# A change to a kernel

A Trainium2 kernel in Tile. Each change is traced through the code before it is run; then its result is given, and at the end why.

## The inputs

The reference program's inputs, by name, type and shape:

~~~text
x: float32 [32, 512, 256]
adj: float32 [512, 512]
L0_gnn_W1: float32 [512, 256]
L0_gnn_b1: float32 [256]
L0_gnn_W2: float32 [256, 1]
L0_gnn_b2: float32 [1]
L0_gnn_Wa: float32 [256, 256]
L0_gnn_ba: float32 [256]
L0_gnn_Wm: float32 [256, 256]
L0_gnn_bm: float32 [256]
L0_gnn_beta1: float32 []
L0_gnn_beta2: float32 []
L0_gnn_beta3: float32 []
L1_gnn_W: float32 [256, 256]
L1_gnn_b: float32 [256]
L2_gnn_W1: float32 [256, 256]
L2_gnn_W2: float32 [256]
L2_gnn_b2: float32 [1]
L2_gnn_bias2: float32 [256]
L3_gnn_W1: float32 [512, 256]
L3_gnn_b1: float32 [256]
L3_gnn_W2: float32 [256, 1]
L3_gnn_b2: float32 [1]
L3_gnn_Wa: float32 [256, 256]
L3_gnn_ba: float32 [256]
L3_gnn_Wm: float32 [256, 256]
L3_gnn_bm: float32 [256]
L3_gnn_beta1: float32 []
L3_gnn_beta2: float32 []
L3_gnn_beta3: float32 []
~~~

## The kernel

This version passes the check below. Parts that the changes do not touch are left out, as marked.

~~~python
from contextlib import ExitStack
import concourse.bass as bass
import concourse.tile as tile
from concourse import mybir
from concourse.masks import make_identity
from concourse._compat import with_exitstack
F32 = mybir.dt.float32
BF16 = mybir.dt.bfloat16
I32 = mybir.dt.int32
AF = mybir.ActivationFunctionType
ALU = mybir.AluOpType
AX = mybir.AxisListType
PSUM = bass.MemoryType.PSUM
P = 128
N = 512
D = 256
NC = N // P
# ... lines 18 to 23 stand in the diff
LINES = PANELS * P
LEAD = 3
LEAD_AT_ENDS = 5
TAIL = 6
CELLS = HALF * N
ITEMS = NC * OWN + 2 * PANELS
SPARE = NC // 2 * OWN * P + LINES
GROUP = NB * D
HELD = 8
def mm(nc, out, pairs):
    for n, (lhsT, rhs) in enumerate(pairs):
        nc.tensor.matmul(out, lhsT, rhs, start=(n == 0), stop=(n == len(pairs) - 1))
class Model:
    def __init__(self, ctx, tc, a):
        nc = self.nc = tc.nc
        self.tc, self.a = tc, a
        const = self.const = ctx.enter_context(tc.tile_pool(name="const", bufs=1))
        self.ident = const.tile([P, P], F32, name="ident")
        make_identity(nc, self.ident)
        self.adj = const.tile([P, NC, N], F32, name="adj")
        for c in range(NC):
            nc.sync.dma_start(self.adj[:, c, :], a["adj"][c * P : (c + 1) * P, :])
        self.g0, self.g3 = self.gnn_first("L0_gnn"), self.gnn_first("L3_gnn")
    def rest(self, temp, psum):
        at = 0
        def raw(shape):
            nonlocal at
            n = shape[-1] * (shape[1] if len(shape) == 3 else 1)
            t = temp[:, at : at + n]
            at += n
            return t.rearrange("p (c d) -> p c d", c=shape[1]) if len(shape) == 3 else t
        loads = [self.gnn_loads(w, raw) for w in (self.g0, self.g3)]
        self.others_loads(raw)
        yield
        for w, l in zip((self.g0, self.g3), loads):
            self.gnn_scaled(w, *l)
            yield
        yield from self.others(psum)
# ... lines 62 to 65 left out
    def load(self, name, shape, view, pool=None):
        t = (pool or self.const).tile(shape, F32, name=f"w_{name}")
# ... lines 68 to 73 left out
    def gnn_first(self, L):
# ... lines 75 to 78 left out
        w["W2bc"] = const.tile([P, D], F32, name=f"{L}_W2bc")
        nc.scalar.dma_start(w["W2bc"], a[f"{L}_W2"].rearrange("k o -> (k o)").partition_broadcast(P))
# ... lines 81 to 85 left out
        for key in ("Wa", "Wm"):
            w[key] = const.tile([P, DC, D], F32, name=f"{L}_{key}")
        return w
    def gnn_loads(self, w, raw):
# ... lines 90 to 93 left out
        for key, bias in (("Wa", "ba"), ("Wm", "bm")):
            nc.scalar.dma_start(w[key], a[f"{L}_{key}"].rearrange("(c p) e -> p c e", p=P))
# ... lines 96 to 98 left out
            nc.scalar.dma_start(bc, a[f"{L}_{bias}"].partition_broadcast(P))
            biases[key] = self.column(f"{L}_{bias}"), bc
# ... lines 101 to 112 left out
    def others_loads(self, raw):
        nc, a, const = self.nc, self.a, self.const
        self.b_1 = self.column("L1_gnn_b")
        self.w2 = self.column("L2_gnn_W2")
# ... lines 117 to 124 left out
    def others(self, psum):
# ... lines 126 to 134 left out
        for c in range(DC):
            pq = psum()[:, 0:1]
            mm(nc, pq, [(self.W1_2[:, r, c * P : (c + 1) * P], self.w2[:, r, :]) for r in range(DC)])
# ... lines 138 to 144 left out
class Counts:
    def __init__(self, ctx, m):
        nc, tc, const = m.nc, m.tc, m.const
        self.lines = const.tile([P, NC], F32, name="lines")
        self.diag = const.tile([P, NC], F32, name="diag")
        self.excess = const.tile([1, 1], I32, name="excess")
        with tc.tile_pool(name="c_sb", bufs=2) as sb, tc.tile_pool(name="c_ps", bufs=1, space=PSUM) as ps:
            ones = sb.tile([P, N], F32, name="c_ones", bufs=1)
            nc.vector.memset(ones, 1.0)
            count = sb.tile([P, NC], F32, name="count", bufs=1)
            there = sb.tile([P, NC], F32, name="c_there", bufs=1)
            for c in range(NC):
                cs, at = slice(c * P, (c + 1) * P), slice(c, c + 1)
                mask = sb.tile([P, N], F32, name="mask")
                nc.vector.scalar_tensor_tensor(
                    mask, m.adj[:, c, :], 0.0, ones, ALU.not_equal, ALU.mult, accum_out=count[:, at]
                )
                junk = sb.tile([P, P], F32, name="djunk")
                nc.vector.scalar_tensor_tensor(
                    junk, m.adj[:, c, cs], 1.0, m.ident, ALU.mult, ALU.mult, accum_out=self.diag[:, at]
                )
            nc.vector.tensor_scalar(there, self.diag, 0.0, None, ALU.not_equal)
            nc.vector.tensor_tensor(count, count, there, ALU.subtract)
            nc.vector.tensor_scalar(self.lines, count, float(-OWN), 0.0, ALU.add, ALU.max)
            pc = ps.tile([1, NC], F32, name="pc")
            nc.tensor.matmul(pc, ones[:, 0:1], self.lines, start=True, stop=True)
            half = sb.tile([1, 2], F32, name="half")
            nc.vector.tensor_reduce(half, pc.rearrange("p (h c) -> p h c", h=2), AX.X, ALU.add)
            most = sb.tile([1, 1], F32, name="most")
            nc.vector.tensor_reduce(most, half, AX.X, ALU.max)
            nc.vector.tensor_scalar(self.excess, most, float(-LINES), None, ALU.add)
# ... lines 176 to 179 left out
class Edges:
    def __init__(self, m, pool):
        nc = self.nc = m.nc
        self.m = m
        self.iu = pool.tile([P, 2 * PANELS], I32, name="iu")
        self.iv, self.cell = (pool.tile([P, ITEMS], I32, name=n) for n in ("iv", "cell"))
        self.value = pool.tile([P, ITEMS], F32, name="value")
        self.inode = pool.tile([P, 2 * PANELS], I32, name="inode")
        order = [item_of(0, j) for j in range(OWN // 2)]
        for lead, other in ((0, 2), (2, 1), (1, 3)):
            for j in range(OWN // 2):
                order += [item_of(lead, OWN // 2 + j), item_of(other, j)]
        tail = [panel_of(h, q) for h in range(2) for q in range(PANELS)]
        for j in range(OWN // 2):
            order.append(item_of(3, OWN // 2 + j))
            order += tail[j : j + 1]
        self.order = order
    def value_of(self, j):
        k = self.order.index(j)
        return self.value[:, k : k + 1]
    def half_of(self, j):
        return j // OWN // 2 if j < NC * OWN else (j - NC * OWN) // PANELS
    def build(self, counts, adjT, lists, psum, big, tmp):
# ... lines 203 to 214 left out
        before = fl[:, 0:P]
        nc.gpsimd.memset(before, 1.0)
        nc.gpsimd.affine_select(before, before, [[1, P]], ALU.is_gt, 0.0, 0, -1)
        line = fl[:, P : P + LINES]
        nc.gpsimd.iota(line, [[1, LINES]], 0, 0, allow_small_or_imprecise_dtypes=True)
# ... lines 220 to 223 left out
        step, halfstep = sheet(OWN), sheet(OWN)
        nc.gpsimd.iota(step, [[1, OWN]], 1, 0, allow_small_or_imprecise_dtypes=True)
# ... lines 226 to 229 left out
        spare = sheet(NC * OWN)
        nc.gpsimd.iota(
            spare, [[0, 2], [OWN * P, 2], [P, OWN]], CELLS, 1, allow_small_or_imprecise_dtypes=True
        )
        rows = []
        for _ in range(2):
            rows.append(big(F32, 2048).rearrange("p (c a v) -> p c a v", c=2, a=2))
        rows = [rows[c // 2][:, c % 2] for c in range(NC)]
        pb = psum()[:, 0:NC]
        base, end = sheet(NC), sheet(NC)
        for c in range(NC):
# ... lines 241 to 245 left out
            pairs = [(before, counts.lines[:, at])]
            if c % 2:
                pairs.append((ones[:, 0:P], counts.lines[:, c - 1 : c]))
            mm(nc, pb[:, at], pairs)
            nc.gpsimd.tensor_copy(rows[c][:, 1, :], m.adj[:, c, :])
            nc.gpsimd.tensor_tensor(rows[c][:, 1, cs], rows[c][:, 1, cs], off, ALU.mult)
            yield
        nc.vector.tensor_scalar(base, pb, float(-OWN), None, ALU.add)
        nc.vector.tensor_tensor(end, pb, counts.lines, ALU.add)
        bf2 = big(BF16, 4096)
        full = bf2[:, 0 : NC * LINES].rearrange("p (c s) -> p c s", c=NC)
        for c in (0, 2, 1, 3):
# ... lines 258 to 260 left out
            nc.vector.tensor_scalar(rows[c][:, 0, :], pr, base[:, at], None, ALU.add)
            nc.sync.dma_start(lists[c * P : (c + 1) * P, :], rows[c].rearrange("p a v -> p (a v)"))
            nc.gpsimd.tensor_scalar(full[:, c, :], line, end[:, at], None, ALU.is_ge)
            yield
        acc, v, there, t = (sheet(NC * OWN) for _ in range(4))
        for c in (0, 2, 1, 3):
            if c == 1:
# ... lines 268 to 273 left out
                u, node, slot, start, sp, vp, therep, tp = (sheet(2 * PANELS) for _ in range(8))
# ... lines 275 to 279 left out
                nc.vector.tensor_scalar(self.iu, node, 2.0, None, ALU.mult)
                nc.gpsimd.iota(slot, [[0, 2], [P, PANELS]], 0, 1, allow_small_or_imprecise_dtypes=True)
                nc.vector.tensor_scalar(start, u, float(N), None, ALU.mult)
                nc.vector.tensor_scalar(sp, slot, float(CELLS + NC // 2 * OWN * P), None, ALU.add)
# ... lines 284 to 286 left out
                two = tmp.tile([P, 2, 2 * N], F32, name="got", tag="eT")
                for k in range(2 * PANELS):
                    if k < 2:
                        gots.append(two[:, k, :])
                    else:
                        gots.append(tmp.tile([P, 2 * N], F32, name=f"got{k}", tag=("h1", "hT1")[k - 2]))
# ... lines 293 to 296 left out
            js = slice(c * OWN, (c + 1) * OWN)
            target, bias = sheet(OWN), sheet(OWN)
            nc.vector.tensor_scalar(target, step, base[:, at], None, ALU.add)
            nc.vector.tensor_scalar(bias, halfstep, base[:, at], None, ALU.add)
            for k in range(OWN):
                j = slice(c * OWN + k, c * OWN + k + 1)
                junk = bf2[:, 2048 + k % 2 * N :][:, 0:N]
                nc.vector.scalar_tensor_tensor(
                    junk,
                    rows[c][:, 0, :],
                    target[:, k : k + 1],
                    rows[c][:, 1, :],
                    ALU.is_equal,
                    ALU.mult,
                    accum_out=self.value_of(c * OWN + k),
                )
                junk = bf2[:, 3072 + k % 2 * N :][:, 0:N]
                nc.scalar.activation(
                    junk, rows[c][:, 0, :], AF.Sign, bias=bias[:, k : k + 1], scale=-1.0, accum_out=acc[:, j]
# ... lines 316 to 318 left out
            nc.vector.tensor_scalar(v[:, js], acc[:, js], 0.5, float(N // 2), ALU.mult, ALU.add)
            self.slots(js, v, there, t, row[:, at], spare)
            yield
        for k in range(2 * PANELS):
# ... lines 323 to 325 left out
            nc.vector.scalar_tensor_tensor(
                junk, rank, tp[:, at], adj, ALU.is_equal, ALU.mult, accum_out=self.value_of(NC * OWN + k)
# ... lines 328 to 330 left out
        self.slots(slice(NC * OWN, ITEMS), vp, therep, tp, start, sp, 0)
        yield
    def slots(self, js, v, there, t, start, spare, off=None):
        nc = self.nc
        at = js if off is None else slice(off, off + js.stop - js.start)
        v, there, t, spare = v[:, at], there[:, at], t[:, at], spare[:, at]
        nc.vector.tensor_scalar(there, v, float(N), None, ALU.is_lt)
        nc.vector.tensor_scalar(v, v, float(N - 1), None, ALU.min)
        nc.vector.tensor_scalar(self.iv[:, js], v, 2.0, 1.0, ALU.mult, ALU.add)
        if off is None:
            nc.vector.scalar_tensor_tensor(t, v, start, spare, ALU.add, ALU.subtract)
        else:
            nc.vector.tensor_tensor(t, v, start, ALU.add)
            nc.vector.tensor_tensor(t, t, spare, ALU.subtract)
# ... lines 345 to 356 stand in the diff
    def __init__(self, ctx, m, counts, xr, outr, B):
        self.m, self.nc, self.tc, self.counts = m, m.nc, m.tc, counts
        tc = m.tc
        self.xr, self.outr = xr, outr
# ... lines 361 to 367 stand in the diff
        self.xT, self.x2T = (self.dram.tile([B, P, DC, N], F32, name=n) for n in ("xT", "x2T"))
        self.e = Edges(m, pool("edges", 1))
        self.adjT = pool("adjT1", 1).tile([P, NC, N], F32, name="adjT")
        self.grp = pool("grp", 2)
        self.act, self.small, self.gath = pool("act", 1), pool("small", 2), pool("gath", 5)
        self.ps = pool("ps", 7, space=PSUM)
        self.ps_f1 = pool("ps_f1", 1, space=PSUM)
        self.later, self.bigs, self.given, self.marks = None, 0, None, {}
    def psum(self):
        return self.ps.tile([P, N], F32, name="pst", tag="pst")
    def weave(self, streams):
        order = []
        for k, (_, times, _) in enumerate(streams):
            order += [(at, k, j) for j, at in enumerate(times)]
        due, running = [], set()
        def run(k, j):
            g, times = streams[k][:2]
            room = next(g, None)
            if j == len(times) - 1:
                for _ in g:
                    raise AssertionError("more pieces than told")
            return room
        def fill(upto):
            while len(due) > upto:
                run(*due.pop(0))
        for _, k, j in sorted(order):
            kind, end = streams[k][2], len(streams[k][1]) - 1
            if kind == "fill":
                due.append((k, j))
                fill(HELD if running else 0)
# ... lines 398 to 400 left out
            elif j == 0 and kind != "free":
                fill(0)
# ... lines 403 to 405 left out
            if room and due:
                fill(len(due) - (1 if len(due) < HELD // 2 else 2))
            if kind == "main" and j == end:
                running.remove(k)
        fill(0)
# ... lines 411 to 414 left out
    def mark(self):
        for engine, names in self.marks.items():
            names.append(self.last_of(engine))
    def behind(self, ins):
        names = self.marks.setdefault(ins.ins.engine, [])
        if len(names) > 1 and names[-2]:
            order = mybir.DependencyInfo(mybir.DependencyClass.NoSync, mybir.DependencyReason.DATA)
            self.tc.add_manual_dep(ins.ins, names[-2], order, reason="behind the middle stage")
    def big(self, dtype, n, layer=None):
        self.bigs += 1
        if layer is None:
            layer = 3 if self.bigs <= NC else 0
        return self.act.tile([P, n], dtype, name="big", tag=f"SA{layer}", bufs=NC)
    def setup(self):
        for w in (self.m.g0, self.m.g3):
            self.nc.vector.tensor_scalar(w["nb2"], w["b2"], -1.0, None, ALU.mult)
        self.zero = self.act.tile([P, GROUP], F32, name="zero", tag="hWa3")
        self.nc.gpsimd.memset(self.zero, 0.0)
        edges = self.built = self.e.build(self.counts, self.adjT, self.lists, self.psum, self.big, self.act)
        for _ in range(NC):
            next(edges)
            yield
        self.rest = self.m.rest(self.big(F32, 2048), self.psum)
        next(self.rest)
        self.zeros(self.cells["0"])
        yield
        for _ in range(NC + 2 * (OWN // 2 + 1)):
# ... lines 442 to 455 stand in the diff
        yield from self.rest
    def turned(self, h, name, tag=None):
        nc = self.nc
        hT = self.act.tile([P, DC, N], F32, name=name, tag=tag or name)
        for c in range(DC):
            pt = self.psum()
            for r in range(NC):
                nc.tensor.transpose(pt[:, r * P : (r + 1) * P], h[:, r, c * P : (c + 1) * P], self.m.ident)
            nc.scalar.copy(hT[:, c, :], pt)
# ... lines 465 to 471 stand in the diff
                two = [self.psum() for _ in range(2)]
                for k, pp in enumerate(two):
                    ks = slice((c + k) * P, (c + k + 1) * P)
                    nc.tensor.matmul(pp, hT[:, 0, ks], w["W1"][:, 0::DC, :], start=True, stop=False)
            pp = two[c % 2]
            nc.tensor.matmul(pp, hT[:, 1, cs], w["W1"][:, 1::DC, :], start=False, stop=True)
            puv = self.small.tile([P, 2, D], F32, name="puv", bufs=3)
            nc.vector.tensor_tensor(puv[:, 0, :], pp[:, 0:D], w["b1bc"], ALU.add)
            nc.scalar.copy(puv[:, 1, :], pp[:, D:])
            both = self.small.tile([P, D], F32, name="both", bufs=1)
            nc.vector.tensor_tensor(both, pp[:, D:], puv[:, 0, :], ALU.add)
            nc.vector.scalar_tensor_tensor(
                both, both, 0.0, w["W2bc"], ALU.max, ALU.mult, accum_out=g.self_s[:, c, b : b + 1]
            )
            self.settle()
            self.later = lambda c=c, puv=puv: nc.sync.dma_start(rows[:, c, :, b, :], puv)
            yield
    def settle(self):
        if self.later:
            self.later()
        self.later = None
    def exp_of(self, w, t):
        self.behind(self.nc.scalar.activation(t, t, AF.Exp, bias=w["nb2"], scale=-1.0))
    def sigmoid_of(self, t):
        self.behind(self.nc.vector.tensor_scalar(t, t, 1.0, None, ALU.add))
        self.nc.vector.reciprocal(t, t)
    def put(self, g, half, at, s):
        self.nc.gpsimd.indirect_dma_start(
            out=g.cells[half], out_offset=bass.IndirectOffsetOnAxis(ap=at, axis=0), in_=s, in_offset=None
        )
    def fetch(self, rows, g, at):
# ... lines 503 to 520 stand in the diff
                diagonal = diagonal.rearrange("(c p a) b -> p c a b", p=P, a=N + 1)[:, :, 0, :]
# ... lines 522 to 528 stand in the diff
                ready.append((e.half_of(j), e.cell[:, j : j + 1], g.s[:, k, :]))
# ... lines 530 to 537 stand in the diff
                else:
                    self.fetch(t, g, e.iu[:, j - NC * OWN : j - NC * OWN + 1])
# ... lines 540 to 550 stand in the diff
                r = ready.pop(at)
# ... lines 552 to 558 stand in the diff
        self.half = 1
        for n in range(lead):
            fetch(n)
            yield
        todo = [(2, lambda: self.exp_of(w, own)), (4, own_1)]
        done = 0
# ... lines 565 to 570 stand in the diff
                fetch(k + lead)
# ... lines 572 to 585 stand in the diff
            if k % 4 == 3 or k >= ITEMS - 3:
                ks = slice(done, k + 1)
                near = spare or k >= ITEMS - 5
                todo.append((k + (1 if near else 3), lambda ks=ks: self.exp_of(w, g.s[:, ks, :].rearrange(flat))))
                todo.append((k + (1 if near else 4), lambda ks=ks: run_1(ks)))
                done = k + 1
            while todo and todo[0][0] <= k:
                todo.pop(0)[1]()
            yield
        for _, f in todo:
            f()
        for _ in range(TAIL - 1):
            put()
            yield
        while ready:
# ... lines 601 to 612 stand in the diff
        if hWa is None:
            hWa = self.act.tile([P, NC, D], F32, name=f"hWa{layer}")
        for c in range(0, NC, 2):
            pp = self.psum()
            for k in range(2):
                cs = slice((c + k) * P, (c + k + 1) * P)
                mm(nc, pp[:, k * D : (k + 1) * D], [(hT[:, d, cs], w["Wa"][:, d, :]) for d in range(DC)])
            nc.scalar.copy(hWa[:, c : c + 2, :], by_two(pp))
            yield hWa
    def mhT(self, h, hT, layer, mhT=None):
        nc = self.nc
        if mhT is None:
            mhT = self.act.tile([P, DC, N], F32, name=f"mhT{layer}")
# ... lines 626 to 630 left out
    def first(self, g, i):
        def load(b):
            h = self.act.tile([P, NC, D], F32, name="h0", tag="h", bufs=2)
# ... lines 634 to 636 left out
        for b in range(NB):
            ahead = load(b + 1) if b < NB - 1 else None
            hT = self.turned(h, "hT0", "hT")
            yield
            self.nc.scalar.dma_start(self.xT[i + b], hT)
            yield from self.pre(g, b, hT)
            h = ahead
        self.settle()
    def middle_before(self, g0, i):
        self.given = []
        for b in range(NB):
# ... lines 648 to 650 left out
            hWa = both[:, 0, :].rearrange("p (c d) -> p c d", c=NC)
            mhT = both[:, 1, :].rearrange("p (c n) -> p c n", c=DC)
            for _ in self.hWa(g0, hT, 0, hWa):
                yield
            for _ in self.mhT(h, hT, 0, mhT):
                yield
            self.given.append((hWa, mhT))
    def middle(self, g0, g3, i):
        SA = self.load(g0, 0)
        given, self.given = self.given, None
        h, hT = self.fresh(i, given)
        hT = hT()
        hWa = None
        if not given:
            for hWa in self.hWa(g0, hT, 0):
                yield
        flat = self.flat(SA, 0)
        for b in range(NB):
            keep = [h, hT, hWa, flat]
            yield from self.middle_one(g0, g3, b, i + b, SA, keep, given)
            h, hT, hWa, flat = keep
        self.settle()
    def flat(self, SA, b):
        flat = self.act.tile([P, NC, N], F32, name="flat", tag="eT")
        for r in range(NC):
            self.nc.scalar.copy(flat[:, r, :], SA[r][:, :, b])
        return flat
    def fresh(self, i, given=None):
        h = None
        if not given:
            h = self.act.tile([P, NC, D], F32, name="h1")
            self.nc.sync.dma_start(h, self.xr[i])
        def turned():
            hT = self.act.tile([P, DC, N], F32, name="hT1")
            self.nc.sync.dma_start(hT, self.xT[i])
            return hT
        return h, turned
    def middle_one(self, g0, g3, b, i, SA, keep, given):
        nc, m, w = self.nc, self.m, g0.w
        act, small, psum = self.act, self.small, self.psum
        h, hT, hWa, flat = keep
        if given:
            hWa, mhT = given[b]
# ... lines 694 to 697 left out
        sums = []
        for c in range(DC):
            cs = slice(c * P, (c + 1) * P)
            pz = psum()
            for r in range(NC):
                nc.tensor.matmul(pz, hWa[:, r, cs], flat[:, r, :], start=(r == 0), stop=False)
            sums.append(pz)
            yield
        for c, pz in enumerate(sums):
# ... lines 707 to 712 left out
        more = b < NB - 1
        if more:
            keep[0], turned = self.fresh(i + 1, given)
        zW = act.tile([P, NC, D], F32, name="zW", tag="hWa0")
# ... lines 717 to 728 left out
        yT = act.tile([P, DC, N], F32, name="yT")
        for c in range(DC):
            py = psum()
            mm(nc, py, [(zW[:, r, c * P : (c + 1) * P], self.adjT[:, r, :]) for r in range(NC)])
            nc.scalar.activation(yT[:, c, :], py, AF.Relu, bias=m.b_1[:, c, :])
            nc.vector.tensor_tensor(yT[:, c, :], yT[:, c, :], zT[:, c, :], ALU.add)
            yield c == DC - 1
        feats = act.tile([P, NC, D + 1], F32, name="feats", tag="mhT0")
        eT = act.tile([P, NC, N], F32, name="eT")
        if more:
            keep[1] = turned()
            ahead = None if given else self.hWa(g0, keep[1], 0)
        pns = [psum() for _ in range(NC)]
        for r in range(DC):
            for ic, pn in enumerate(pns):
                nc.tensor.matmul(
                    pn[:, 0 : D + 1],
                    yT[:, r, ic * P : (ic + 1) * P],
# ... lines 747 to 754 left out
        fcol = small.tile([P, NC, 1], F32, name="fcol", bufs=1)
        nc.vector.tensor_scalar(fcol, feats[:, :, D : D + 1], m.twob2, None, ALU.add)
        f1 = self.ps_f1.tile([P, N], F32, name="f1")
        for ic in range(NC):
            nc.tensor.transpose(
                f1[:, ic * P : (ic + 1) * P], feats[:, ic, D : D + 1].to_broadcast([P, P]), m.ident
            )
        exs = []
        for ic in range(NC):
            cols = small.tile([P, 4], F32, name="cols", bufs=4)
            mn, total, rs = (cols[:, k : k + 1] for k in range(3))
            ex = small.tile([P, N], F32, name="ex", bufs=4)
# ... lines 767 to 772 left out
            exs.append(ex)
            yield True
            if ic > 1:
                self.put_back(eT, ic - 2, exs[ic - 2])
                yield True
        for ic in (NC - 2, NC - 1):
            if more and ahead:
                keep[2] = next(ahead)
                yield
            self.put_back(eT, ic, exs[ic])
            yield True
        xT = yT
        for c in range(DC):
            cs = slice(c * P, (c + 1) * P)
            pv = psum()
            mm(nc, pv, [(feats[:, jc, cs], eT[:, jc, :]) for jc in range(NC)])
            nc.vector.scalar_tensor_tensor(xT[:, c, :], pv, m.bias2[:, c, :], yT[:, c, :], ALU.add, ALU.add)
            yield c == DC - 1
# ... lines 791 to 797 stand in the diff
                for d in range(DC):
                    at = k * D + d * P
                    nc.tensor.transpose(pt[:, at : at + P], xT[:, d, (c + k) * P : (c + k + 1) * P], m.ident)
            x2 = small.tile([P, 2, D], F32, name="x2", tag="ex", bufs=4)
            nc.scalar.copy(x2, by_two(pt))
            nc.scalar.dma_start(self.x2s[i][:, c : c + 2, :], x2)
            yield
    def put_back(self, eT, ic, ex):
        nc = self.nc
        pt = self.psum()
        for jc in range(NC):
            js = slice(jc * P, (jc + 1) * P)
            nc.tensor.transpose(pt[:, js], ex[:, js], self.m.ident)
        nc.scalar.copy(eT[:, :, ic * P : (ic + 1) * P], by_two(pt, NC))
    def x2_of(self, i):
        h = self.act.tile([P, NC, D], F32, name="h3", tag="h", bufs=2)
        self.nc.sync.dma_start(h, self.x2s[i])
        return h
    def x2T_of(self, i):
# ... lines 817 to 843 stand in the diff
        for c in range(0, NC, 2):
            both = slice(c, c + 2)
            nc.vector.scalar_tensor_tensor(o[:, both, :], h[:, both, :], w["beta1"], bias, ALU.mult, ALU.add)
        halves = []
        for c in range(0, NC, 2):
            pz = self.psum()
            for k in range(2):
                cs = slice((c + k) * P, (c + k + 1) * P)
                for r in range(NC):
                    nc.tensor.matmul(
                        pz[:, k * D : (k + 1) * D], SA[r][:, cs, b], hWa[:, r, :], start=(r + k == 0), stop=False
                    )
            halves.append(pz)
            yield
        for c, pz in zip(range(0, NC, 2), halves):
            for k in range(2):
                cs = slice((c + k) * P, (c + k + 1) * P)
                for d in range(DC):
                    nc.tensor.matmul(
                        pz[:, k * D : (k + 1) * D], mhT[:, d, cs], w["Wm"][:, d, :], start=False, stop=(k * d == 1)
                    )
            nc.vector.tensor_tensor(o[:, c : c + 2, :], by_two(pz), o[:, c : c + 2, :], ALU.add)
            yield
    def last(self, g, i):
        nc = self.nc
        h, hT = self.x2_of(i), self.x2T_of(i)
        SA = self.load(g, 3)
        ahead = self.x2_of(i + 1)
        done = None
        for b in range(NB):
            for hWa in self.hWa(g, hT, 3):
                yield
            if done is not None:
                nc.sync.dma_start(self.outr[i + b - 1], done)
                if b < NB - 1:
                    ahead = self.x2_of(i + b + 1)
            for mhT in self.mhT(h, hT, 3):
                yield
            if b < NB - 1:
                hT = self.x2T_of(i + b + 1)
            yield from self.sums(g, b, h, h, SA, hWa, mhT)
            done, h = h, ahead
# ... lines 886 to 892 stand in the diff
        times.append(a + (b - a) * at / sum(shares))
        at += share
    return times
def edge_times(ahead, a, b, behind, lead=LEAD):
    step = (b - a) / ITEMS
    first = [ahead + j * min(step, (a - ahead) / lead) for j in range(lead)]
    return first + spread(even(ITEMS), a, b) + spread(even(TAIL), b, behind)
def middle_shares(given):
    hWa = [] if given else [1.7, 1.7]
    shares = list(hWa)
    for b in range(NB):
        more = hWa if b < NB - 1 else []
# ... lines 905 to 908 left out
        shares += [2.8, 4.5] + [0.4] * NC + [0.5, 0.5]
    return shares + [0.1]
@with_exitstack
def sparse_path(ctx, m, counts, xr, outr, B):
    sp = Sparse(ctx, m, counts, xr, outr, B)
    last = B // NB - 1
    streams = [
# ... lines 916 to 925 stand in the diff
            edges0 = edge_times(-0.292, -0.27, -0.03, -0.02, LEAD_AT_ENDS)
        elif t == 1:
            first = spread(FIRST, -0.28, -0.06)
            edges0 = edge_times(0.02, 0.07, start - 0.06, start - 0.04)
        else:
            first = spread(FIRST, start - 0.86, start - 0.6)
            edges0 = edge_times(start - 0.552, start - 0.505, start - 0.06, start - 0.04)
# ... lines 933 to 957 stand in the diff
    nc, tc, a = m.nc, m.tc, m.a
    keep = ctx.enter_context(tc.tile_pool(name="keep", bufs=1))
    act = ctx.enter_context(tc.tile_pool(name="dact", bufs=1))
    hidp = ctx.enter_context(tc.tile_pool(name="hid", bufs=4))
    small = ctx.enter_context(tc.tile_pool(name="dsmall", bufs=2))
    ps_s = ctx.enter_context(tc.tile_pool(name="ps_s", bufs=2, space=PSUM))
    ps = ctx.enter_context(tc.tile_pool(name="dps", bufs=5, space=PSUM))
    def psum(n=N):
# ... lines 966 to 970 left out
    for _ in m.rest(keep.tile([P, 2048], F32, name="raw"), psum):
        pass
    for c in range(DC):
        nc.vector.tensor_copy(q_bc[:, c, :], m.WT_2[:, c, D : D + 1].to_broadcast([P, P]))
# ... lines 975 to 978 left out
    for w in (m.g0, m.g3):
        w = dict(w)
        L = w["L"]
        slide = keep.tile([P, DC, 2 * G - 1], F32, name=f"{L}_slide")
        nc.vector.memset(slide, 0.0)
        w2 = keep.tile([P, DC, 1], F32, name=f"{L}_w2")
        nc.gpsimd.dma_start(w2, a[f"{L}_W2"].rearrange("(c p) o -> p c o", p=P))
        nc.vector.tensor_copy(slide[:, :, G - 1 : G], w2)
# ... lines 987 to 990 left out
        weights.append(w)
    g0, g3 = weights
# ... lines 993 to 996 left out
    def transposed(src, name):
        t = act.tile([P, DC, N], F32, name=name, tag="srcT", bufs=2)
# ... lines 999 to 1004 left out
    def gnn(h, w, dest):
        hT = transposed(h, "dhT")
        puT = act.tile([P, DC, N], F32, name="puT")
        pvT = act.tile([P, DC, N], F32, name="pvT")
        for kc in range(DC):
            ks = slice(kc * P, (kc + 1) * P)
            pu = psum()
            mm(nc, pu, [(w["W1"][:, c, ks], hT[:, c, :]) for c in range(DC)])
            nc.scalar.activation(puT[:, kc, :], pu, AF.Identity, bias=w["b1"][:, kc, :])
            pv = psum()
            mm(nc, pv, [(w["W1"][:, DC + c, ks], hT[:, c, :]) for c in range(DC)])
# ... lines 1016 to 1021 left out
        SA = act.tile([P, NC, N], F32, name="dSA")
        turn = 0
        for uc in range(NC):
# ... lines 1025 to 1044 left out
            nc.scalar.activation(SA[:, uc, :], s, AF.Sigmoid, bias=w["b2"])
            nc.vector.tensor_tensor(SA[:, uc, :], SA[:, uc, :], m.adj[:, uc, :], ALU.mult)
        aT = act.tile([P, DC, N], F32, name="aT")
        for c in range(DC):
            pa = psum()
            mm(nc, pa, [(h[:, r, c * P : (c + 1) * P], SA[:, r, :]) for r in range(NC)])
# ... lines 1051 to 1078 left out
    def layer2(y):
        yT = transposed(y, "dyT")
        f1 = act.tile([P, N], F32, name="df1")
        pf = psum()
        mm(nc, pf, [(q_bc[:, c, :], yT[:, c, :]) for c in range(DC)])
# ... lines 1084 to 1088 left out
        for c in range(NC):
            pn = psum(D + 1)
            mm(nc, pn, [(yT[:, r, c * P : (c + 1) * P], m.WT_2[:, r, :]) for r in range(DC)])
# ... lines 1092 to 1095 left out
        for ic in range(NC):
# ... lines 1097 to 1108 left out
            for jc in range(NC):
                js = slice(jc * P, (jc + 1) * P)
                nc.tensor.transpose(pt[:, js], ex[:, js], m.ident)
            eT = small.tile([P, N], F32, name="deT")
# ... lines 1113 to 1129 left out
def adj_seq_kernel(ctx: ExitStack, tc: tile.TileContext, a: dict, out: bass.AP):
    nc = tc.nc
    x = a["x"]
    B = x.shape[0]
# ... lines 1134 to 1136 left out
    counts = Counts(ctx, m)
# ... lines 1138 to 1149 left out
_OUT = ((32, 512, 256), "float32")
def kernel(**inputs):
# ... lines 1152 to 1162 left out
    shape, dtype = _OUT
# ... lines 1164 to 1168 left out
~~~

## The check

Each version is built for the chip and then run in the instruction-level simulator with its race detector on. The run must end, and the outputs must be finite and agree with the reference within bounds. A version can fail by a data race, a semaphore race, a deadlock, NaN or inf, wrong values, a read of memory that it has not written, or a refusal by the build. The simulator fills memory that was never written with NaN and refuses most reads of bytes that still belong to an earlier tile. Tile gives a tile its slot at its first write; tiles of one tag take their slots in the order in which the code first writes them, while other ready work may be reordered; a deadlock over slots is found when the kernel is built.

## Change 1, to the kernel above

~~~diff
--- before.py
+++ after.py
@@ -18,6 +18,7 @@
 DC = D // P
 G = 32
 NB = 4
+HB = NB // 2
 HALF = NC // 2 * P
 OWN = 8
 PANELS = 2
@@ -345,12 +346,13 @@
         nc.vector.tensor_tensor(t, t, there, ALU.mult)
         nc.vector.tensor_tensor(self.cell[:, js], t, spare, ALU.add)
 class Group:
-    def __init__(self, sp, w, name):
-        self.w = w
-        self.table = sp.dram.tile([2 * N, GROUP], F32, name=f"table_{name}")
-        self.cells = sp.cells[name[0]]
-        self.s = sp.grp.tile([P, ITEMS, NB], F32, name=f"s{name[0]}")
-        self.self_s = sp.grp.tile([P, NC, NB], F32, name=f"self_s{name[0]}")
+    def __init__(self, sp, w, name, nb=NB):
+        self.w, self.nb = w, nb
+        self.table = sp.dram.tile([2 * N, nb * D], F32, name=f"table_{name}")
+        self.cells = sp.cells[name.partition("_")[0]]
+        by_b = "p (k b) -> p k b"
+        self.s = sp.grp.tile([P, ITEMS * NB], F32, name=f"s{name[0]}")[:, 0 : ITEMS * nb].rearrange(by_b, b=nb)
+        self.self_s = sp.grp.tile([P, NC * NB], F32, name=f"self_s{name[0]}")[:, 0 : NC * nb].rearrange(by_b, b=nb)
 def by_two(t, n=2):
     return t.rearrange("p (c d) -> p c d", c=n)
 class Sparse:
@@ -361,7 +363,8 @@
         pool = lambda n, b, **k: ctx.enter_context(tc.tile_pool(name=n, bufs=b, **k))
         self.dram = pool("dram", 1, space=bass.MemoryType.DRAM)
         self.cells = {
-            k: [self.dram.tile([CELLS + SPARE, NB], F32, name=f"cells_{k}{q}") for q in range(2)] for k in "03"
+            k: [self.dram.tile([CELLS + SPARE, nb], F32, name=f"cells_{k}_{q}") for q in range(2)]
+            for k, nb in (("0", NB), ("3", NB), ("3a", HB), ("3b", HB))
         }
         self.lists = self.dram.tile([N, 2 * N], F32, name="lists")
         self.x2s = self.dram.tile([B, P, NC, D], F32, name="x2s")
@@ -442,14 +445,15 @@
             next(edges)
             yield
     def zeros_behind(self):
-        self.behind(self.nc.vector.memset(self.zero, 0.0))
-        self.zeros(self.cells["3"])
-        yield
+        for k in ("3", "3a", "3b"):
+            self.behind(self.nc.vector.memset(self.zero, 0.0))
+            self.zeros(self.cells[k])
+            yield
     def zeros(self, cells):
         for c in cells:
             flat = c[0:CELLS, :].rearrange("(q p a) b -> q p (a b)", q=4, p=P)
             for q in range(4):
-                self.nc.gpsimd.dma_start(flat[q], self.zero)
+                self.nc.gpsimd.dma_start(flat[q], self.zero[:, 0 : flat.shape[2]])
     def setup_behind(self):
         yield from self.built
     def setup_rest(self):
@@ -465,7 +469,7 @@
         return hT
     def pre(self, g, b, hT):
         nc, w = self.nc, g.w
-        rows = g.table.rearrange("(c p k) (b d) -> p c k b d", p=P, k=2, b=NB)
+        rows = g.table.rearrange("(c p k) (b d) -> p c k b d", p=P, k=2, b=g.nb)
         for c in range(NC):
             cs = slice(c * P, (c + 1) * P)
             if c % 2 == 0:
@@ -503,18 +507,18 @@
         self.nc.gpsimd.indirect_dma_start(
             out=rows, out_offset=None, in_=g.table, in_offset=bass.IndirectOffsetOnAxis(ap=at, axis=0)
         )
-    def edges(self, g, spare=()):
-        nc, e, w = self.nc, self.e, g.w
+    def edges(self, g, spare=(), panels=None):
+        nc, e, w, nb = self.nc, self.e, g.w, g.nb
         flat = "p c b -> p (c b)"
         own = g.self_s.rearrange(flat)
         ready, fetched = [], {}
         lead = LEAD_AT_ENDS if spare else LEAD
         tags = [None] * 5 + list(spare)
-        mine = {}
+        mine, held = {}, {}
         places = g.table.rearrange("(c p k) n -> c k p n", p=P, k=2)
         def own_1():
             self.sigmoid_of(own)
-            diag = self.counts.diag.unsqueeze(2).to_broadcast([P, NC, NB])
+            diag = self.counts.diag.unsqueeze(2).to_broadcast([P, NC, nb])
             nc.vector.tensor_tensor(g.self_s, g.self_s, diag, ALU.mult)
             for q in range(2):
                 diagonal = g.cells[q][q * HALF : q * HALF + HALF * (N + 1), :]
@@ -522,7 +526,7 @@
                 nc.sync.dma_start(diagonal, g.self_s[:, 2 * q : 2 * q + 2, :])
         def run_1(ks):
             self.sigmoid_of(g.s[:, ks, :].rearrange(flat))
-            value = e.value[:, ks].unsqueeze(2).to_broadcast([P, ks.stop - ks.start, NB])
+            value = e.value[:, ks].unsqueeze(2).to_broadcast([P, ks.stop - ks.start, nb])
             nc.vector.tensor_tensor(g.s[:, ks, :], g.s[:, ks, :], value, ALU.mult)
             for k in range(ks.start, ks.stop):
                 j = e.order[k]
@@ -530,8 +534,10 @@
         def fetch(n):
             j = e.order[n]
             c = j // OWN
-            if c >= NC or c not in mine:
-                t = self.gath.tile([P, GROUP], F32, name="mine", bufs=3)
+            if j in held:
+                t = held.pop(j)
+            elif c >= NC or c not in mine:
+                t = self.gath.tile([P, GROUP], F32, name="mine", bufs=3)[:, 0 : nb * D]
                 if c < NC:
                     nc.sync.dma_start(t, places[c, 0])
                     mine[c] = t
@@ -540,11 +546,17 @@
             else:
                 t = mine[c]
             if tag := tags[n % len(tags)]:
-                rows = self.act.tile([P, GROUP], F32, name="rows_more", tag=tag)
+                rows = self.act.tile([P, GROUP], F32, name="rows_more", tag=tag)[:, 0 : nb * D]
             else:
-                rows = self.gath.tile([P, GROUP], F32, name="rows")
+                rows = self.gath.tile([P, GROUP], F32, name="rows")[:, 0 : nb * D]
             self.fetch(rows, g, e.iv[:, j : j + 1])
             fetched[n] = rows, t
+        def hold():
+            js = [j for j in e.order if j >= NC * OWN]
+            t = self.act.tile([P, 2 * GROUP // (nb * D), nb * D], F32, name="held", tag=panels)
+            for k, j in enumerate(js):
+                held[j] = t[:, k, :]
+                self.fetch(held[j], g, e.iu[:, j - NC * OWN : j - NC * OWN + 1])
         def put():
             at = next((n for n, r in enumerate(ready) if r[0] != self.half), 0)
             if ready:
@@ -552,7 +564,7 @@
                 self.half = r[0]
                 self.put(g, *r)
         def sums(k, rows):
-            for b in range(NB):
+            for b in range(nb):
                 part = rows[:, b * D : (b + 1) * D]
                 self.behind(nc.scalar.activation(part, part, AF.Identity, accum_out=g.s[:, k, b : b + 1]))
         summed = []
@@ -565,6 +577,8 @@
         for k in range(ITEMS):
             for _ in range(2 if spare and len(ready) > 2 else 1):
                 put()
+            if k == LEAD_AT_ENDS and panels:
+                hold()
             rows, other = fetched.pop(k)
             self.behind(nc.vector.tensor_tensor(rows, rows, other, ALU.add))
             if k + lead < ITEMS:
@@ -572,14 +586,14 @@
             if summed:
                 summed.pop(0)()
             if spare or k % 2 == 1 and k < ITEMS - 3:
-                by_entry = rows.rearrange("p (b d) -> p b d", b=NB)
-                w2 = w["W2bc"].unsqueeze(1).to_broadcast([P, NB, D])
+                by_entry = rows.rearrange("p (b d) -> p b d", b=nb)
+                w2 = w["W2bc"].unsqueeze(1).to_broadcast([P, nb, D])
                 nc.vector.scalar_tensor_tensor(by_entry, by_entry, 0.0, w2, ALU.max, ALU.mult)
                 summed.append(lambda k=k, rows=rows: sums(k, rows))
                 if spare:
                     summed.pop(0)()
             else:
-                for b in range(NB):
+                for b in range(nb):
                     part = rows[:, b * D : (b + 1) * D]
                     at = g.s[:, k, b : b + 1]
                     nc.vector.scalar_tensor_tensor(part, part, 0.0, w["W2bc"], ALU.max, ALU.mult, accum_out=at)
@@ -601,12 +615,15 @@
             put()
         yield
     def load(self, g, layer):
-        tiles = []
+        tiles, nb = [], g.nb
+        per = NB // nb
         for c in range(NC):
-            t = self.act.tile([P, N, NB], F32, name=f"SA{layer}", bufs=NC)
+            if c % per == 0:
+                tile = self.act.tile([P, N * NB], F32, name=f"SA{layer}", bufs=NC)
+            t = tile[:, c % per * N * nb : (c % per + 1) * N * nb]
             cells = g.cells[c // 2][c % 2 * P * N : (c % 2 + 1) * P * N, :]
-            self.nc.gpsimd.dma_start(t.rearrange("p v b -> p (v b)"), cells.rearrange("(p v) b -> p (v b)", p=P))
-            tiles.append(t)
+            self.nc.gpsimd.dma_start(t, cells.rearrange("(p v) b -> p (v b)", p=P))
+            tiles.append(t.rearrange("p (v b) -> p v b", b=nb))
         return tiles
     def hWa(self, g, hT, layer, hWa=None):
         nc, w = self.nc, g.w
@@ -791,7 +808,7 @@
         nc.sync.dma_start(self.x2T[i], xT)
         if more:
             keep[3] = self.flat(SA, b + 1)
-        yield from self.pre(g3, b, xT)
+        yield from self.pre(g3[b // g3[0].nb], b % g3[0].nb, xT)
         for c in range(0, NC, 2):
             pt = psum()
             for k in range(2):
@@ -817,27 +834,26 @@
         hT = self.act.tile([P, DC, N], F32, name="hT3", tag="hT")
         self.nc.sync.dma_start(hT, self.x2T[i])
         return hT
-    def last_before(self, g, i):
+    def last_before(self, w, i):
         self.ends = []
-        for b in range(NB):
-            h, hT = self.x2_of(i + b), self.x2T_of(i + b)
+        for b, tag in enumerate(("hT", "hWa0", "hT", "mhT0")):
+            hT = self.act.tile([P, DC, N], F32, name="hT3", tag=tag)
+            self.nc.sync.dma_start(hT, self.x2T[i + b])
+            h = self.x2_of(i + b)
             both = self.big(F32, 2048, 0).rearrange("p (k n) -> p k n", k=2)
             hWa = both[:, 0, :].rearrange("p (c d) -> p c d", c=NC)
             mhT = both[:, 1, :].rearrange("p (c n) -> p c n", c=DC)
-            for _ in self.hWa(g, hT, 3, hWa):
+            for _ in self.hWa(w, hT, 3, hWa):
                 yield
             for _ in self.mhT(h, hT, 3, mhT):
                 yield
             self.ends.append((hWa, mhT))
     def last_behind(self, g, i):
-        ahead = [self.x2_of(i), self.x2_of(i + 1)]
+        hs = [self.x2_of(i + b) for b in range(g.nb)]
         SA = self.load(g, 3)
-        for b in range(NB):
-            o = ahead.pop(0)
-            yield from self.sums(g, b, o, o, SA, *self.ends[b])
+        for b, o in enumerate(hs):
+            yield from self.sums(g, b, o, o, SA, *self.ends.pop(0))
             self.nc.sync.dma_start(self.outr[i + b], o)
-            if b < NB - 2:
-                ahead.append(self.x2_of(i + b + 2))
     def sums(self, g, b, h, o, SA, hWa, mhT):
         nc, w = self.nc, g.w
         bias = w["bbc"].unsqueeze(1).to_broadcast([P, 2, D])
@@ -886,7 +902,7 @@
         nc.sync.dma_start(self.outr[i + NB - 1], done)
 def even(n):
     return [1.0] * n
-FIRST, LAST, AHEAD, BEHIND = even(NB * 5 + 1), even(NB * 8 + 1), even(NB * 4 + 1), even(NB * 4 + 1)
+FIRST, LAST, AHEAD, BEHIND = even(NB * 5 + 1), even(NB * 8 + 1), even(NB * 4 + 1), even(HB * 4 + 1)
 def spread(shares, a, b):
     times, at = [], 0.0
     for share in shares:
@@ -916,10 +932,12 @@
         (sp.setup(), spread(even(NC + 1 + NC + 2 * (OWN // 2 + 1) + 1), -0.40, -0.295), ""),
         (sp.setup_behind(), spread(even(2 * (OWN // 2 + 1) + 2 * PANELS + 4), -0.285, -0.16), ""),
         (sp.setup_rest(), spread(even(7), -0.26, -0.20), ""),
-        (sp.zeros_behind(), spread(even(2), 0.15, 0.2), ""),
+        (sp.zeros_behind(), [0.17, 0.5, 0.75, 0.76], ""),
     ]
     for t in range(last + 1):
-        g0, g3 = Group(sp, m.g0, f"0_{t}"), Group(sp, m.g3, f"3_{t}")
+        g0 = Group(sp, m.g0, f"0_{t}")
+        ends = (("3a", HB), ("3b", HB)) if t == last else (("3", NB),)
+        g3 = [Group(sp, m.g3, f"{k}_{t}", nb) for k, nb in ends]
         start, end = (max(0.0, k - 0.47) for k in (t, t + 1))
         if t == 0:
             first = spread(FIRST, -0.385, -0.30)
@@ -933,25 +951,30 @@
         edges3 = edge_times(end + 0.003, end + 0.05, end + 0.48, end + 0.54)
         behind = end + 0.56, end + 1.13
         if t == last - 1:
-            edges3 = edge_times(end + 0.003, end + 0.05, end + 0.46, end + 0.5)
-            behind = end + 0.7, end + 1.06
+            edges3 = edge_times(end + 0.003, end + 0.05, end + 0.41, end + 0.44)
+            behind = end + 0.55, end + 1.02
         if t == last:
             end -= 0.2
-            edges3 = edge_times(end + 0.003, end + 0.02, end + 0.45, end + 0.46, LEAD_AT_ENDS)
-            behind = end + 0.29, end + 0.45
+            half = start + 0.55 * (end - start)
+            streams += [
+                (sp.edges(g3[0]), edge_times(half, half + 0.02, end - 0.02, end), "free"),
+                (sp.edges(g3[1], ("yT", "h1", "hT1"), "eT"), edge_times(end + 0.003, end + 0.02, end + 0.3, end + 0.31, LEAD_AT_ENDS), "free"),
+                (sp.last_before(g3[0], t * NB), spread(AHEAD, end + 0.05, end + 0.19), ""),
+                (sp.last_behind(g3[0], t * NB), spread(BEHIND, end + 0.24, end + 0.3), ""),
+                (sp.last_behind(g3[1], t * NB + HB), spread(BEHIND, end + 0.32, end + 0.4), ""),
+            ]
+        else:
+            streams += [
+                (sp.edges(g3[0]), edges3, "free"),
+                (sp.last(g3[0], t * NB), spread(LAST, *behind), "fill"),
+            ]
         streams += [
             (sp.first(g0, t * NB), first, "fill"),
             (sp.edges(g0, ("yT", "mhT0", "hWa0") if t == 0 else ()), edges0, ""),
             (sp.middle(g0, g3, t * NB), spread(middle_shares(t == 0), start, end), "main"),
-            (sp.edges(g3, ("yT", "h1", "hT1") if t == last else ()), edges3, "free"),
         ]
         if t == 0:
             streams.append((sp.middle_before(g0, 0), spread(AHEAD, -0.15, -0.03), ""))
-        if t < last:
-            streams.append((sp.last(g3, t * NB), spread(LAST, *behind), "fill"))
-        else:
-            streams.append((sp.last_before(g3, t * NB), spread(AHEAD, *behind), ""))
-            streams.append((sp.last_behind(g3, t * NB), spread(BEHIND, end + 0.5, end + 0.6), ""))
     sp.weave(streams)
 @with_exitstack
 def dense_path(ctx, m, xr, outr, B):
~~~

### Trace

1. Hunks in the diff's order.
- `HB = 2` is new.
- `Group` takes `nb`; its table is `[1024, nb*256]`, its cells key is the text before "_", and `s`/`self_s` are cut from fixed-size tiles.
- `cells` gains "3a" and "3b", two DRAM tiles each.
- `zeros_behind` now runs three rounds; `zeros` slices `self.zero`.
- `pre` and `edges` use `g.nb`. `edges` gains `panels`, with a `held` tile and `hold()`.
- `load` packs `NB//nb` chunks into each SA tile.
- `middle_one` calls `pre` on `g3[b // g3[0].nb]`.
- `last_before` takes its hT tiles under tags hT, hWa0, hT, mhT0. `last_behind` runs per half.
- In the schedule, the last group's edges split into 3a, from `half` inside the middle, and 3b, after it.

2. Shapes. `CELLS` = 256*512 = 131072. For nb=2, `flat[q]` is `[128, 131072*2/512]` = `[128, 512]`, and `self.zero[:, 0:512]` matches. For nb=4 it is 1024 = GROUP. In `load`, per=2: c=0 takes floats 0 to 1023 of a 2048-float tile, c=1 takes 1024 to 2047, and c=2 opens the second tile. All four chunks fit exactly.

3. Names. "3a_7".partition("_")[0] is "3a", "0_0" gives "0", and both keys exist. `name[0]` is "3" for both halves, so the last turn puts two tiles through tags s3 and self_s3 (bufs 2). `self_s` of 3b is first written by `pre` at b=2 of the last middle. Its slot comes from group 6, whose edges are told to end at end+0.44, which is start+0.44 of the last middle. The b=2 `pre` comes later than that, so no slot cycle appears.

4. `zeros_behind` times. Three yields plus the exhausting piece are four, and the list has four entries. The tile under tag `hWa3` is still `self.zero` at 0.75; `hWa3` from `last` of group 0 starts at 0.53+0.56 = 1.09. This is settled.

5. `hold()`. There are 4 panels. The tile is `[P, 2048/512=4, 512]`, 8 KiB per partition, the size of eT (4*512 floats). In `order` the panels stand at 29, 31, 33 and 35. With lead 5, position 29 is fetched at k=24, and `hold` runs at k=5, so `held[j]` is written before use. eT's readers in the last middle are traced before end+0.003. No fault.

6. Tags of `last_before`. hWa0 and mhT0 are used by the middle, which is traced complete by `end`, while these are written from end+0.05. `ends` uses four SA0 tiles with bufs 4, after the middle's SA0 readers. `h` has bufs 2; the four `h3` tiles are each consumed by `mhT` before their successors, then two per `last_behind`. Each SA3 load takes two of four slots. No deadlock shows.

7. The early start of 3a. Question: is table 3a entirely written, in traced order, before its first fetch? `pre` does not issue its own write at once:
`self.settle()`
`self.later = lambda c=c, puv=puv: nc.sync.dma_start(rows[:, c, :, b, :], puv)`
Each piece issues the previous piece's write and leaves its own pending. For b=0: c=0 pends; c=1 issues c=0; c=3 issues c=2 and leaves c=3 pending. For b=1: c=0 issues (b=0, c=3); ...; c=3 issues (b=1, c=2) and leaves (b=1, c=3) pending. That write goes out at the next `settle()`.

8. Which `settle()` comes next? The printed callers are `pre`, the end of `first`, and the end of `middle` (after its whole loop). After `yield from self.pre(...)`, `middle_one` goes on with transposes and x2 writes; no settle is printed. `first` of the last group ended at start-0.6, and no later `first` exists. `last` prints none, nor does `edges`. So the pending write is issued by the b=2 `pre`, c=0.

9. Times, for the last turn (t=7, B=32): start = 6.53 and end = 7.53-0.2 = 7.33, so half = 6.53+0.55*0.8 = 6.97. In `middle_shares`, without given, 3.4 comes in front and 3.4 with each b but the last, so every quarter has roughly the same sum and b=1 ends near 0.5. The `pre` pieces are `[0.4] * NC` near the end of each b, before `[0.5, 0.5]`, so b=2's `pre` falls near 0.75, about 7.1. Part of the list is left out (905 to 908), but `pre` stands at the end of b either way.

10. The 3a edges take their three lead fetches between 6.97 and 6.99, then fetch from 6.99 to 7.31 with three ahead. So the first trips precede the pending write in traced order by about 0.14 of a turn, roughly 16 of the 36 items. Tile draws dependencies from that order: the later write is made to wait for the fetch, not the reverse. The order is protected, but it is the wrong one.

11. Which bytes are missing? `"(c p k) (b d) -> p c k b d"`: c=3 and b=1 means nodes 384 to 511, both k, columns 256 to 511 of table 3a. The table is a DRAM tile of its own per group, `table_3a_7`, so nothing else wrote them. `fetch` gathers whole rows by `e.iv` = 2*v+1 with v any neighbour. Any of the first items naming a neighbour v ≥ 384 reads those bytes. With 128 partitions per item, a neighbour there is to be expected; `(0, 2)` and the item lists do not exclude it.

12. What follows? The gathered row's second half is NaN. `tensor_tensor(rows, rows, other, ALU.add)` would keep NaN. Old code started edges3 at end+0.003, after `middle`'s closing `self.settle()`; the new start at `half` loses that. Could 3b suffer likewise? It starts after `end`, where that closing settle has run, so it is clean.

13. Other new accesses. `x2_of` and `x2T_of` in `last_before` are read after `end`, when all four b are written. `BEHIND` has 2*4+1 = 9 pieces for two `sums` of 4 yields plus the exhausting one; `AHEAD` is 17 for four times (2+2) under the printed parts. `self.half` is shared, but 3a ends at `end` before 3b starts.

14. Weighing. Slots, shapes and names close. The pending (b=1, c=3) write behind the 3a fetches does not close on any printed line. A settle in one of the left-out parts of `middle_one` would save it, but none is visible. The expected failure is a gather of unwritten DRAM, which the simulator holds as NaN. Whether it is reported as a read of unwritten bytes or as NaN is the remaining doubt. As the fill is NaN, NaN is forecast first.

Verdict before the run: it produces NaN or inf (chance of passing: 14 in 100).

### Result

The version deadlocked.

~~~text
DeadlockException: Deadlock detected!
Tile SA3_25574 (needed by I-25575, InstDMACopy from kernel.py::625) is waiting for a slot of tag 'SA3' (without tag= or offset=, a tile's tag is its name) of pool 'act' (bufs=4); all of that tag's slots are held by SA3_24201, SA3_24203, SA3_24205, SA3_24207.
Tile hT3_25064 (needed by I-25065, InstDMACopy from kernel.py::841) is waiting for a slot of tag 'hT' of pool 'act' (bufs=1); all of that tag's slots are held by hT3_25025.
Tile h3_25185 (needed by I-25186, InstDMACopy from kernel.py::831) is waiting for a slot of tag 'h' of pool 'act' (bufs=2); all of that tag's slots are held by h3_24976, h3_25066.
If the tiles on a line above must be live at the same time, raise bufs= for their tag or give some of them another tag.
  line 1188, in kernel: with _tile.TileContext(nc) as tc:
~~~

## Trying a fix

The first message line is a `load` for `last_behind` behind SA3_24201 to SA3_24207, four slots likely of group 6's `last`. The next is hT3_25064 from `last_before` (line 841) behind hT3_25025; h3_25185 from `x2_of` (831) finds h3_24976 and h3_25066. Group 6's `last` runs 6.53+0.55 to 6.53+1.02 = 7.55. The change starts `last_before` at 7.33+0.05 = 7.38, formerly 7.62, inside it. Its h3_25066 likely takes one of two `h` slots; its hT waits for group 6's `mhT`, traced later behind its matmuls over the same PSUM tag. A repair must start `last_before` after 7.55 and keep its successors behind it; compressing `last` would crowd the middle. Separately, steps 7 to 12 find b=1's pending table write, which needs a settle before `half`.

~~~diff
--- before.py
+++ after.py
@@ -810,4 +810,5 @@
             keep[3] = self.flat(SA, b + 1)
         yield from self.pre(g3[b // g3[0].nb], b % g3[0].nb, xT)
+        self.settle()
         for c in range(0, NC, 2):
             pt = psum()
@@ -960,7 +961,7 @@
                 (sp.edges(g3[0]), edge_times(half, half + 0.02, end - 0.02, end), "free"),
                 (sp.edges(g3[1], ("yT", "h1", "hT1"), "eT"), edge_times(end + 0.003, end + 0.02, end + 0.3, end + 0.31, LEAD_AT_ENDS), "free"),
-                (sp.last_before(g3[0], t * NB), spread(AHEAD, end + 0.05, end + 0.19), ""),
-                (sp.last_behind(g3[0], t * NB), spread(BEHIND, end + 0.24, end + 0.3), ""),
-                (sp.last_behind(g3[1], t * NB + HB), spread(BEHIND, end + 0.32, end + 0.4), ""),
+                (sp.last_before(g3[0], t * NB), spread(AHEAD, end + 0.23, end + 0.29), ""),
+                (sp.last_behind(g3[0], t * NB), spread(BEHIND, end + 0.3, end + 0.36), ""),
+                (sp.last_behind(g3[1], t * NB + HB), spread(BEHIND, end + 0.37, end + 0.45), ""),
             ]
         else:
~~~

Group 6's `last` is traced by 7.55, `last_before` starts at 7.56, and the two `last_behind` streams follow at 7.63 and 7.70, so the h, hT and SA3 users no longer interleave. The added settle issues the b=1, c=3 write before 6.97 if the left-out shares place b=1 as step 9 estimates. No piece count or tile size changes. The remaining risk is another slot cycle among the 3b edges or a shared-state fault that the deadlock hid. Chance of passing: 77 in 100.

The patched version passed the check.

The pass confirms that the two hunks together let the build order its instructions and keep values right; the patched version was not run on a chip. The patch cures the slot fault, and gives up the overlap of `last_before` with group 6's `last`: the tail now ends at 7.78 instead of 7.73. The added `self.settle()` runs for every b, though only b = 1 needs it. Neither hunk was tested alone. "A repair must start `last_before` after 7.55" is stricter than the rule: the cycle only has to be broken, and the message itself names more slots or other tags, which were not tried.

## Why change 1 failed

The deciding rule is the slot order of the settled Tile rules: tiles of one tag are first written in code order. It holds for `pst` as for `hT`, so the printed `hWa` matmuls of the earlier stream's b = 3 queue behind those of `last_before`, a link that the message does not name. This closes a cycle: `hT3_25064` of `last_before` waits for `hT3_25025` of group 6's `last`, whose last readers belong to b = 3, and the PSUM tiles of those readers wait behind PSUM tiles whose matmuls read `hT3_25064`. The SA3 line follows from it, as the four tiles of group 6 are still to be read by its b = 3. Before the change, `last` ended at 6.53 + 1.06 = 7.59 and `last_before` began at 7.62, which kept the two apart.

On a chip. The build stops while the instructions are being ordered, so no program exists and nothing reaches a chip.

The trace in hindsight. Step 6 failed: "the four `h3` tiles are each consumed by `mhT` before their successors ... No deadlock shows". It compared the tags only with the middle, as if `last_before` had hT and h to itself. Group 6's `last` uses both, through `x2T_of` and `x2_of`. The same step's "Each SA3 load takes two of four slots" holds for the two halves of the last group, but leaves out that `last`: with nb = 4 its `load` writes four tiles. Step 13 places `x2T_of` in `last_before`, but after the change `last_before` reads `self.x2T` itself. Step 9 computed 7.33 for the last turn; the same sum for `behind` of t = 6 would have shown the overlap. Step 14's "Slots, shapes and names close" repeats the error.

The pending write of steps 7 to 12 follows from the printed lines, but no run reached it. The patched version issues it right after the `pre` of b = 1; by step 9's estimate that is before `half`, though the shares in lines 905 to 908 are left out. The NaN forecast also ignored that a build deadlock is met first.

To carry over. When a change moves times of interleaved streams, compute each stream's interval for every turn whose times change and for its neighbours, and check every tag with few slots against all streams then open. Where one stream writes such a tile before the last reader of another's earlier tile of that tag is written, follow what that reader waits for. It deadlocks if all of that tag's slots are held by such earlier tiles and their readers in turn wait, for instance through the order of a second shared tag, for work that needs the new tile.
